# Feed-forward in three bf16 parts, DMA transposes for row maxima and activations, softmax sums through DRAM, and a re-budgeted SBUF and step schedule

A Trainium2 kernel in Tile, reviewed for correctness before it was run.

## The reference

~~~python
import numpy as np
import jax
import jax.numpy as jnp
def _softmax(x, axis=-1):
    return jax.nn.softmax(x, axis=axis)
def _gelu(x):
    return jax.nn.gelu(x, approximate=True)
def _silu(x):
    return jax.nn.silu(x)
def _sigmoid(x):
    return jax.nn.sigmoid(x)
def _layernorm(x, axis=-1, eps=1e-05):
    m = jnp.mean(x, axis=axis, keepdims=True)
    v = jnp.var(x, axis=axis, keepdims=True)
    return (x - m) / jnp.sqrt(v + eps)
def _scatter_add(tgt, idx, src, axis=0):
    return tgt.at[idx].add(src)
def _segment_sum(src, seg, n):
    return jax.ops.segment_sum(src, seg, n)
kernel_name = 'mk_seq_postln_d1_jaxref_r2_810fc7'
def setup_inputs(seed: int=0):
    np.random.seed(seed)
    _w = jnp.asarray
    def _L0_attn_setup():
        import jax, jax.numpy as jnp
        import numpy as np
        NUM_HEADS = 16
        key = jax.random.key(seed)
        kx, kq, kk, kv = jax.random.split(key, 4)
        N, S, D = (2, 2048, 512)
        scale = 1.0 / np.sqrt(D)
        x = jax.random.normal(kx, (N, S, D), dtype=jnp.float32)
        Wq = jax.random.normal(kq, (D, D), dtype=jnp.float32) * scale
        Wk = jax.random.normal(kk, (D, D), dtype=jnp.float32) * scale
        Wv = jax.random.normal(kv, (D, D), dtype=jnp.float32) * scale
        return {'x': x, 'Wq': Wq, 'Wk': Wk, 'Wv': Wv}
    _L0_attn_in = _L0_attn_setup()
    def _L0_ffn_setup():
        import jax, jax.numpy as jnp
        import numpy as np
        MAX_VAL = 100.0
        key = jax.random.key(seed)
        k1, k2, k3 = jax.random.split(key, 3)
        B, S, D_IN, D_OUT = (4, 4096, 512, 512)
        x = jax.random.normal(k1, (B, S, D_IN), dtype=jnp.float32)
        weights = jax.random.normal(k2, (D_OUT, D_IN), dtype=jnp.float32)
        scale = jnp.ones((D_OUT,), dtype=jnp.float32)
        bias = jax.random.normal(k3, (D_OUT,), dtype=jnp.float32)
        return {'x': x, 'weights': weights, 'scale': scale, 'bias': bias}
    _L0_ffn_in = _L0_ffn_setup()
    _d = {'L0_attn_x': _L0_attn_in['x'], 'L0_attn_Wq': _L0_attn_in['Wq'], 'L0_attn_Wk': _L0_attn_in['Wk'], 'L0_attn_Wv': _L0_attn_in['Wv'], 'L0_ffn_weights': _L0_ffn_in['weights'], 'L0_ffn_scale': _L0_ffn_in['scale'], 'L0_ffn_bias': _L0_ffn_in['bias']}
    _x0 = _d['L0_attn_x']
    _d['L0_attn_x'] = jax.random.normal(jax.random.fold_in(jax.random.key(seed), 1), (4, 2048, 512), dtype=_x0.dtype)
    del _x0
    return _d
def reference(L0_attn_x, L0_attn_Wq, L0_attn_Wk, L0_attn_Wv, L0_ffn_weights, L0_ffn_scale, L0_ffn_bias):
    def _L0_attn_ref(x, Wq, Wk, Wv):
        import jax, jax.numpy as jnp
        import numpy as np
        NUM_HEADS = 16
        N, S, D = x.shape
        H = NUM_HEADS
        hd = D // H
        q = (x @ Wq.T).reshape(N, S, H, hd).transpose(0, 2, 1, 3)
        k = (x @ Wk.T).reshape(N, S, H, hd).transpose(0, 2, 1, 3)
        v = (x @ Wv.T).reshape(N, S, H, hd).transpose(0, 2, 1, 3)
        energy = jnp.einsum('nhqd,nhkd->nhqk', q, k)
        attn = jax.nn.softmax(energy / jnp.sqrt(jnp.float32(hd)), axis=3)
        out = jnp.einsum('nhql,nhld->nhqd', attn, v)
        return out.transpose(0, 2, 1, 3).reshape(N, S, D)
    def _L0_ffn_ref(x, weights, scale, bias):
        import jax, jax.numpy as jnp
        import numpy as np
        MAX_VAL = 100.0
        w = (weights >= 0.0).astype(x.dtype) * 2.0 - 1.0
        y = jnp.einsum('bsi,oi->bso', x, w)
        y = y * scale + bias
        y = jnp.clip(y, -MAX_VAL, MAX_VAL)
        return y
    x = L0_attn_x
    x = _layernorm(x + _L0_attn_ref(x, L0_attn_Wq, L0_attn_Wk, L0_attn_Wv), axis=-1)
    x = _layernorm(x + _L0_ffn_ref(x, L0_ffn_weights, L0_ffn_scale, L0_ffn_bias), axis=-1)
    return x
_drawn_inputs = setup_inputs
def setup_inputs(seed=0):
    import zlib
    import numpy as np
    out = dict(_drawn_inputs(seed))
    spreads = {'L0_ffn_scale': (1.0, 0.2)}
    factors = {}
    for name, (base, spread) in spreads.items():
        noise = np.random.default_rng([zlib.crc32(name.encode()), seed]).standard_normal(out[name].shape)
        drawn = base * np.exp(spread * noise) if base else spread * noise
        out[name] = jnp.asarray(drawn.astype(out[name].dtype))
    for name, factor in factors.items():
        out[name] = (out[name] * factor).astype(out[name].dtype)
    return out
~~~

## The kernel before

This version passed the check below.

~~~python
import math
from collections import defaultdict
from contextlib import ExitStack
import concourse.bass as bass
import concourse.tile as tile
from concourse import mybir
from concourse.bass import ds, ts
from concourse.masks import make_identity
from concourse._compat import with_exitstack
F32 = mybir.dt.float32
BF16 = mybir.dt.bfloat16
AF = mybir.ActivationFunctionType
ALU = mybir.AluOpType
AX = mybir.AxisListType
PSUM = bass.MemoryType.PSUM
@with_exitstack
def kernel_body(
    ctx: ExitStack,
    tc: tile.TileContext,
    x: bass.AP,
    wq: bass.AP,
    wk: bass.AP,
    wv: bass.AP,
    w_ffn: bass.AP,
    ffn_scale: bass.AP,
    ffn_bias: bass.AP,
    out: bass.AP,
):
    nc = tc.nc
    B, S, D = x.shape
    P = 128
    H = 16
    HD = D // H
    HG = 4
    NG = H // HG
    DC = D // P
    QB = 512
    NQB = S // QB
    NTQ = QB // P
    NT = S // P
    NKB = S // QB
    EPS = 1e-5
    MAX_VAL = 100.0
    SM_SCALE = 1.0 / math.sqrt(HD)
    STEPS = NQB * NT
    THIRDS = (0, 172, 344, D)
    LEAD = NT + 6
    ctx.enter_context(tc.manual_schedule())
    const = ctx.enter_context(tc.tile_pool(name="const", bufs=1))
    xpool = ctx.enter_context(tc.tile_pool(name="xpool", bufs=2))
    stage = ctx.enter_context(tc.tile_pool(name="stage", bufs=4))
    mpool = ctx.enter_context(tc.tile_pool(name="mpool", bufs=2))
    cpool = ctx.enter_context(tc.tile_pool(name="cpool", bufs=2))
    dram = ctx.enter_context(tc.tile_pool(name="dram", bufs=1, space=bass.MemoryType.DRAM))
    xtpool = ctx.enter_context(tc.tile_pool(name="xtpool", bufs=NQB))
    kpool = ctx.enter_context(tc.tile_pool(name="kpool", bufs=2))
    qpool = ctx.enter_context(tc.tile_pool(name="qpool", bufs=3))
    vpool = ctx.enter_context(tc.tile_pool(name="vpool", bufs=2))
    ppool = ctx.enter_context(tc.tile_pool(name="ppool", bufs=4))
    apool = ctx.enter_context(tc.tile_pool(name="apool", bufs=2))
    work = ctx.enter_context(tc.tile_pool(name="work", bufs=2))
    once = ctx.enter_context(tc.tile_pool(name="once", bufs=1))
    small = ctx.enter_context(tc.tile_pool(name="small", bufs=2))
    psum = ctx.enter_context(tc.tile_pool(name="psum", bufs=1, space=PSUM))
    ps = psum.tile([P, 8, QB], F32, name="ps")
    clock = {"PE": 0.0, "ACT": 0.0, "DVE": 0.0}
    free_at = [0.0] * 8
    form = [None]
    def take():
        i = min(range(8), key=lambda k: free_at[k])
        clock["PE"] = max(clock["PE"], free_at[i])
        free_at[i] = math.inf
        return i
    def runs(shape, us):
        clock["PE"] += us + (0.1 if form[0] != shape else 0.0)
        form[0] = shape
    def spend(engine, us, ready=0.0):
        clock[engine] = max(clock[engine], ready) + us
        return clock[engine]
    def give(i, engine, us):
        free_at[i] = spend(engine, us, clock["PE"] + 0.2) + 0.1
    def cols_of(i, a, b):
        return ps[:, i, : a * b].rearrange("p (a b) -> p a b", a=a)
    ident = const.tile([P, P], F32, name="ident")
    make_identity(nc, ident)
    ident_bf = const.tile([P, P], BF16, name="ident_bf")
    nc.vector.tensor_copy(ident_bf, ident)
    ones_bf = const.tile([P, P], BF16, name="ones_bf")
    nc.vector.memset(ones_bf, 1.0)
    ones = const.tile([P, HD], F32, name="ones")
    nc.vector.memset(ones, 1.0)
    power = const.tile([P, NTQ], F32, name="power")
    nc.vector.memset(power, -0.5)
    eps_t = const.tile([P, 1], F32, name="eps_t")
    nc.vector.memset(eps_t, EPS)
    split = [const.tile([P, NTQ, HG, HD], BF16, name=f"split{i}") for i in range(2)]
    for t in split:
        nc.gpsimd.memset(t, 0.0)
    def load_weight(w, name):
        if name == "ws":
            raw = xpool.tile([P, DC, D], F32, tag="xg", name="raw_ws")
        else:
            raw = ppool.tile([P, DC, D], F32, tag="p", name=f"raw_{name}")
        rows = w.rearrange("(c p) i -> p c i", p=P)
        for cols in [slice(0, D)] if name in ("wv", "ws") else [ts(ic, P) for ic in range(DC)]:
            nc.scalar.dma_start(out=raw[:, :, cols], in_=rows[:, :, cols])
        return raw
    wT = {}
    def transpose_weight(name, ic):
        if ic == 0:
            wT[name] = const.tile([P, DC, D], F32, name=f"{name}T")
        i = take()
        pt = cols_of(i, DC, P)
        for oc in range(DC):
            nc.tensor.transpose(pt[:, oc, :], raws[name][:, oc, ts(ic, P)], ident)
        runs("full", 0.44)
        nc.scalar.copy(wT[name][:, ic, :].rearrange("p (c o) -> p c o", c=DC), pt)
        give(i, "ACT", 0.6)
    def sign_weights():
        ws = raws["ws"]
        nc.gpsimd.tensor_scalar(ws, ws, 0.0, 2.0, ALU.is_ge, ALU.mult)
        for oc in range(DC):
            nc.gpsimd.tensor_scalar(
                ws[:, oc, :], ws[:, oc, :], 1.0, scale_t[:, oc : oc + 1], ALU.subtract, ALU.mult
            )
    raws = {n: load_weight(w, n) for n, w in (("wk", wk), ("wq", wq))}
    scale_t = const.tile([P, DC], F32, name="scale_t")
    bias_bc = const.tile([P, D], F32, name="bias_bc")
    def load_rest():
        for n, w in (("wv", wv), ("ws", w_ffn)):
            raws[n] = load_weight(w, n)
        nc.sync.dma_start(out=scale_t, in_=ffn_scale.rearrange("(c p) -> p c", p=P))
        nc.sync.dma_start(out=bias_bc, in_=ffn_bias.partition_broadcast(P))
    xT = {}
    xin = {}
    res = {}
    xg = {}
    xc = {}
    kT = {}
    qT = {}
    vv = {}
    negm = {}
    parts = {}
    acc = {}
    last_p = {}
    outs = {}
    rec = {}
    coming = [(b, g, j) for b in range(B) for g in range(NQB) for j in range(NTQ)]
    def load_x():
        if coming:
            b, g, j = coming.pop(0)
            xin[b, g, j] = stage.tile([P, D], F32, tag="xs", name="xs")
            nc.sync.dma_start(out=xin[b, g, j], in_=x[b, ds(g * QB + j * P, P), :])
    def transpose_x(b, g, j):
        if j == 0:
            xT[b, g] = xtpool.tile([P, DC, QB], F32, tag="xT", name=f"xT_{b}_{g}")
        xs = xin.pop((b, g, j))
        i = take()
        pt = cols_of(i, DC, P)
        for c in range(DC):
            nc.tensor.transpose(pt[:, c, :], xs[:, ts(c, P)], ident)
        runs("full", 0.44)
        nc.scalar.copy(xT[b, g][:, :, ts(j, P)], pt)
        give(i, "ACT", 0.6)
        load_x()
    def piece(lhs, rhs, dst):
        i = take()
        pp = ps[:, i, :P]
        for c in range(DC):
            nc.tensor.matmul(
                pp, lhsT=lhs(c), rhs=rhs(c), start=(c == 0), stop=(c == DC - 1)
            )
        runs("full", 0.89)
        nc.scalar.copy(dst, pp)
        give(i, "ACT", 0.27)
    def tokens(n, t):
        return lambda c: xT[n // NG, t // NTQ][:, c, ts(t % NTQ, P)]
    def weights(name, n):
        return lambda c: wT[name][:, c, ts(n % NG, P)]
    def project_k(n, t):
        if n not in kT:
            kT[n] = kpool.tile([P, S], F32, tag="kT", name="kT")
        piece(weights("wk", n), tokens(n, t), kT[n][:, ts(t, P)])
    def project_q(n, t):
        qb, j = divmod(t, NTQ)
        if (n, qb) not in qT:
            qT[n, qb] = qpool.tile([P, QB], F32, tag="qT", name="qT")
        piece(weights("wq", n), tokens(n, t), qT[n, qb][:, ts(j, P)])
    def project_v(n, t):
        if n not in vv:
            vv[n] = vpool.tile([P, NT, P], F32, tag="vv", name="vv")
        piece(tokens(n, t), weights("wv", n), vv[n][:, t, :])
    def max_unit(n, qb, u, between):
        qc, kb = divmod(u, NKB)
        if u == 0:
            parts[n, qb] = small.tile([P, NTQ, HG, NKB], F32, tag="part", name="part")
        part = parts[n, qb]
        if n == qb == 0:
            kb, qc = divmod(u, NTQ)
        banks = [take() for _ in range(HG)]
        for h in range(HG):
            rows = slice(h * HD, (h + 1) * HD)
            nc.tensor.matmul(
                ps[:, banks[h], :], lhsT=qT[n, qb][rows, ts(qc, P)],
                rhs=kT[n][rows, ts(kb, QB)], start=True, stop=True,
            )
        runs("rows", 0.86)
        def row_max(h, src):
            nc.vector.tensor_reduce(
                part[:, qc, h : h + 1, kb], src, AX.X, ALU.max, negate=True
            )
        for h in range(HG - 1):
            row_max(h, ps[:, banks[h], :])
            give(banks[h], "DVE", 0.6)
            if h == 0 and between is not None:
                max_parts(*between, banks[h])
                give(banks[h], "DVE", 1.25)
        moved = mpool.tile([P, QB], F32, tag="moved", name="moved")
        nc.scalar.copy(moved, ps[:, banks[-1], :])
        give(banks[-1], "ACT", 0.6)
        def later():
            row_max(HG - 1, moved)
            spend("DVE", 0.6, clock["ACT"])
        return later
    def max_parts(n, qb, i):
        part = parts.pop((n, qb))
        nm = cols_of(i, NTQ, HG)
        sp = split[qb % 2]
        nc.vector.tensor_reduce(nm, part, AX.X, ALU.min)
        nc.vector.tensor_copy(sp[:, :, :, 0], nm)
        nc.vector.tensor_tensor(nm, nm, sp[:, :, :, 0], ALU.subtract)
        nc.vector.tensor_copy(sp[:, :, :, 1], nm)
        nc.vector.tensor_tensor(sp[:, :, :, 2], nm, sp[:, :, :, 1], ALU.subtract)
    def max_rows(n, qb):
        sp = split[qb % 2]
        i = take()
        pt = ps[:, i, : QB // 2].bitcast(BF16)
        for qc in range(NTQ):
            nc.tensor.transpose(
                pt[:, ts(qc, P)], sp[:, qc, :, :].rearrange("p h d -> p (h d)"), ident_bf
            )
        negm[n, qb] = small.tile([P, QB], BF16, tag="negm", name="negm")
        runs("full", 0.23)
        nc.scalar.copy(negm[n, qb], pt)
        give(i, "ACT", 0.6)
    def is_last(n, qb):
        return n == B * NG - 1 and qb == NQB - 1
    def scores(n, qb, kc):
        banks = [take() for _ in range(HG)]
        for h in range(HG):
            rows = slice(h * HD, (h + 1) * HD)
            nc.tensor.matmul(
                ps[:, banks[h], :], lhsT=ones_bf[rows, :], rhs=negm[n, qb][rows, :],
                start=True, stop=False,
            )
        for h in range(HG):
            rows = slice(h * HD, (h + 1) * HD)
            nc.tensor.matmul(
                ps[:, banks[h], :], lhsT=kT[n][rows, ts(kc, P)], rhs=qT[n, qb][rows, :],
                start=False, stop=True,
            )
        runs("rows", 1.08)
        p = ppool.tile([P, HG, QB], F32, tag="p", name="p")
        for h in range(HG):
            nc.scalar.activation(p[:, h, :], ps[:, banks[h], :], AF.Exp, scale=SM_SCALE)
            give(banks[h], "ACT", 0.49)
        return p
    def weighted(pair):
        b = take()
        pb = ps[:, b, :]
        for i, (n, qb, kc, p) in enumerate(pair):
            for h in range(HG):
                cols = slice(h * HD, (h + 1) * HD)
                nc.tensor.matmul(
                    pb[cols, :], lhsT=vv[n][:, kc, cols], rhs=p[:, h, :],
                    start=(i == 0), stop=(i == 1),
                )
        runs("cols", 1.75)
        n, qb, kc, _ = pair[0]
        if is_last(n, qb) and kc >= NT // 2:
            last_sums(pair)
        if kc == 0:
            outs[n, qb] = once.tile([P, QB], F32, tag="oT", name="oT", bufs=2)
            nc.vector.tensor_copy(outs[n, qb], pb)
        else:
            nc.vector.tensor_tensor(outs[n, qb], pb, outs[n, qb], ALU.add)
        give(b, "DVE", 0.6)
    def add_up(n, qb, kc, p, before):
        if kc == 1:
            acc[n, qb] = apool.tile([P, HG, QB], F32, tag="acc", name="acc")
        if 0 < kc < (NT // 2 if is_last(n, qb) else NT - 1):
            a = acc[n, qb]
            nc.gpsimd.tensor_tensor(a, before if kc == 1 else a, p, ALU.add)
        if kc == NT - 1:
            last_p[n, qb] = p
    def ones_times(b, p, start, stop):
        for h in range(HG):
            nc.tensor.matmul(
                ps[h * HD : (h + 1) * HD, b, :], lhsT=ones, rhs=p[:, h, :],
                start=start, stop=stop,
            )
        runs("cols", 0.86)
    sums = []
    def last_sums(pair):
        for n, qb, kc, p in pair:
            if kc == NT // 2:
                sums.append(take())
            ones_times(sums[0], p, kc == NT // 2, kc == NT - 1)
            if kc == NT - 3:
                ones_times(sums[0], acc.pop((n, qb)), False, False)
    def denominators(n, qb):
        if is_last(n, qb):
            b = sums[0]
        else:
            b = take()
            ones_times(b, last_p.pop((n, qb)), True, False)
            ones_times(b, acc.pop((n, qb)), False, True)
        dT = once.tile([P, QB], F32, tag="dT", name="dT")
        nc.scalar.copy(dT, ps[:, b, :])
        give(b, "ACT", 0.6)
        acc[n, qb] = dT
    def turn_back(src):
        i = take()
        pt = cols_of(i, NTQ, P)
        for t in range(NTQ):
            nc.tensor.transpose(pt[:, t, :], src[:, ts(t, P)], ident)
        runs("full", 0.44)
        return i, pt.rearrange("p t (h r) -> p t h r", h=HG)
    def reciprocals(n, qb):
        i, pd = turn_back(acc.pop((n, qb)))
        rec[n, qb] = small.tile([P, NTQ, HG, 1], F32, tag="rec", name="rec")
        nc.vector.reciprocal(rec[n, qb], pd[:, :, :, 0:1])
        give(i, "DVE", 0.3)
    def load_columns(n, qb):
        b, g = divmod(n, NG)
        if n == B * NG - 1:
            return
        xc[n, qb] = cpool.tile([P, NTQ, P], F32, tag="xc", name="xc")
        nc.sync.dma_start(
            out=xc[n, qb],
            in_=x[b, ds(qb * QB, QB), ts(g, P)].rearrange("(j p) d -> p j d", p=P),
        )
    def add_attention(n, qb):
        b, g = divmod(n, NG)
        i, pt = turn_back(outs.pop((n, qb)))
        by = rec.pop((n, qb)).to_broadcast([P, NTQ, HG, HD])
        nc.vector.tensor_tensor(pt, pt, by, ALU.mult)
        last = n == B * NG - 1
        cols = xg[b, qb][:, :, ts(g, P)] if last else xc.pop((n, qb))
        heads = cols.rearrange("p t (h r) -> p t h r", h=HG)
        nc.vector.tensor_tensor(heads, pt, heads, ALU.add)
        give(i, "DVE", 1.25)
        if last:
            return
        if g == 0:
            res[b, qb] = dram.tile([QB, D], F32, tag=f"res{qb}", name=f"res_{b}_{qb}", bufs=2)
        nc.sync.dma_start(
            out=res[b, qb][:, ts(g, P)].rearrange("(j p) d -> p j d", p=P), in_=cols
        )
    class Finish:
        def __init__(self, b, g):
            self.b, self.g = b, g
            self.mv, self.rs, self.nb, self.nT, self.rows_rs = {}, {}, {}, {}, {}
        def load_last(self):
            rows = ds(self.g * QB, QB)
            t = xtpool.tile([P, NTQ, D], F32, tag="xT", name="xg_last")
            done = slice(0, (NG - 1) * P)
            nc.sync.dma_start(
                out=t[:, :, done],
                in_=res.pop((self.b, self.g))[:, done].rearrange("(j p) d -> p j d", p=P),
            )
            nc.sync.dma_start(
                out=t[:, :, done.stop :],
                in_=x[self.b, rows, done.stop :].rearrange("(j p) d -> p j d", p=P),
            )
            xg[self.b, self.g] = t
        def load(self):
            xg[self.b, self.g] = xpool.tile([P, NTQ, D], F32, tag="xg", name="xg")
            nc.sync.dma_start(
                out=xg[self.b, self.g],
                in_=res.pop((self.b, self.g)).rearrange("(j p) d -> p j d", p=P),
            )
        def row(self, j):
            return xg[self.b, self.g][:, j, :]
        def stats(self, i, j):
            if j == 0:
                self.mv[i] = small.tile([P, NTQ, 2], F32, tag=f"mv{i}", name="mv")
            st = small.tile([P, 6], F32, tag="st", name="st")
            nc.vector.bn_stats(st, self.row(j))
            nc.vector.bn_aggr(self.mv[i][:, j, :], st)
            spend("DVE", 0.85)
        def rstd(self, i, a=0, z=NTQ):
            ve = small.tile([P, z - a], F32, tag=f"ve{z - a}", name="ve")
            nc.scalar.activation(ve, self.mv[i][:, a:z, 1], AF.Identity, bias=eps_t)
            rs = small.tile([P, z - a], F32, tag=f"rs{i}{z - a}", name="rs", bufs=4 // (z - a) + 1)
            nc.gpsimd.tensor_tensor(rs, ve, power[:, a:z], ALU.pow)
            for j in range(a, z):
                self.rs[i, j] = rs[:, j - a : j - a + 1]
            self.rows_rs[i, a] = rs
        def shift(self, i, a=0, z=NTQ):
            neg = small.tile([P, z - a], F32, tag=f"neg{z - a}", name="neg")
            nc.scalar.activation(neg, self.rows_rs.pop((i, a)), AF.Identity, scale=-1.0)
            nb = small.tile([P, z - a], F32, tag=f"nb{i}{z - a}", name="nb", bufs=4 // (z - a) + 1)
            for j in range(a, z):
                self.nb[i, j] = nb[:, j - a : j - a + 1]
                nc.scalar.activation(
                    self.nb[i, j], self.mv[i][:, j, 0:1], AF.Identity,
                    scale=neg[:, j - a : j - a + 1],
                )
            spend("ACT", 0.25 + 0.2 * (z - a))
        def norm(self, i, j):
            nc.scalar.activation(
                self.row(j), self.row(j), AF.Identity,
                bias=self.nb[i, j], scale=self.rs[i, j],
            )
            spend("ACT", 0.8)
        def turn(self, j):
            i = take()
            pt = cols_of(i, DC, P)
            for c in range(DC):
                nc.tensor.transpose(pt[:, c, :], self.row(j)[:, ts(c, P)], ident)
            runs("full", 0.44)
            self.nT[j] = work.tile([P, DC, P], F32, tag="nT", name="nT", bufs=4)
            nc.scalar.copy(self.nT[j], pt)
            give(i, "ACT", 0.6)
        def ffn(self, j, third):
            cols = slice(0, D) if third is None else slice(THIRDS[third], THIRDS[third + 1])
            i = take()
            py = ps[:, i, : cols.stop - cols.start]
            for c in range(DC):
                nc.tensor.matmul(
                    py, lhsT=self.nT[j][:, c, :], rhs=wT["ws"][:, c, cols],
                    start=(c == 0), stop=(c == DC - 1),
                )
            runs("full", 6.8e-3 * (cols.stop - cols.start))
            nc.vector.tensor_tensor(py, py, bias_bc[:, cols], ALU.add)
            nc.vector.tensor_scalar(py, py, MAX_VAL, -MAX_VAL, ALU.min, ALU.max)
            dst = self.row(j)[:, cols]
            nc.vector.tensor_tensor(dst, dst, py, ALU.add)
            give(i, "DVE", 0.5 + 3.1e-3 * (cols.stop - cols.start))
        def store_tile(self, j):
            nc.sync.dma_start(
                out=out[self.b, ds(self.g * QB + j * P, P), :], in_=self.row(j)
            )
        def store(self):
            nc.sync.dma_start(
                out=out[self.b, ds(self.g * QB, QB), :].rearrange("(j p) d -> p j d", p=P),
                in_=xg.pop((self.b, self.g)),
            )
    N = B * NG
    total = N * STEPS
    ahead = {}
    behind = defaultdict(list)
    tasks = {"col": [], "small": [], "big": []}
    def at(step, f, *args):
        behind[step].append(lambda: f(*args))
    def task(kind, first, last, f, *args, after=None, gap=1):
        tasks[kind].append((last, first, len(tasks[kind]), f, args, after, gap))
        return kind, len(tasks[kind]) - 1
    def finish(b, qb, a, every, w, lag):
        f = Finish(b, qb)
        at(a, f.load)
        for j in range(NTQ):
            at(a + 2 + j, f.stats, 1, j)
        at(a + 6, f.rstd, 1)
        at(a + 7 + lag, f.shift, 1)
        for j in range(NTQ):
            t = a + 8 + lag + every * j
            at(t, f.norm, 1, j)
            turned = task("small", t + 1, t + 3, f.turn, j)
            for k in range(3):
                task("big", t + 2, t + w, f.ffn, j, k, after=turned)
            at(t + w, f.stats, 2, j)
        e = a + 9 + lag + every * (NTQ - 1) + w
        at(e, f.rstd, 2)
        at(e + 1 + lag, f.shift, 2)
        for j in range(NTQ):
            at(e + 2 + lag + j, f.norm, 2, j)
        at(e + 5 + lag, f.store)
    def finish_last(qb, last):
        f = Finish(B - 1, qb)
        at(last - 9, f.load_last)
        a = last + 7
        late = qb == NQB - 2
        for j in range(NTQ):
            at(a + j // 2, f.stats, 1, j)
        at(a + 2, f.rstd, 1)
        at(a + 4, f.shift, 1)
        ffns = []
        for j in range(NTQ):
            t = a + 5 + (j if late else 2 * j)
            by = t + 6
            at(t, f.norm, 1, j)
            if late:
                by = total + (-1, 1, 4, 5)[j]
            turned = task("small", t + 1, t + 3, f.turn, j, after=ffns[j - 2] if j > 1 else None)
            for k in [None] if late else range(3):
                ffn = task("big", by if late else t + 2, by, f.ffn, j, k, after=turned)
            ffns.append(ffn)
            at(by + late, f.stats, 2, j)
        e = total + 7 if late else a + 18
        at(e, f.rstd, 2)
        at(e + 2, f.shift, 2)
        for j in range(NTQ):
            at(e + 3 + j, f.norm, 2, j)
        at(e + 7, f.store)
    def finish_end(qb, last):
        f = Finish(B - 1, qb)
        at(last - 9, f.load_last)
        for j in range(NTQ + 1):
            if j < NTQ:
                at(total + 3, f.stats, 1, j)
                at(total + 3, f.rstd, 1, j, j + 1)
            if j:
                at(total + 3, f.shift, 1, j - 1, j)
                at(total + 3, f.norm, 1, j - 1)
        for j in range(NTQ):
            t = total + (6, 6, 7, 8)[j]
            turned = task("small", t, t, f.turn, j)
            t = total + 7 + j
            task("big", t, t, f.ffn, j, None, after=turned)
            at(t, f.stats, 2, j)
            at(t, f.rstd, 2, j, j + 1)
            at(t + 1, f.shift, 2, j, j + 1)
            at(t + 1, f.norm, 2, j)
            at(t + 1, f.store_tile, j)
    turned = {}
    start = -LEAD - 5
    for ic in range(DC):
        task("small", -10, -2, transpose_weight, "wv", ic)
        task("small", 4, 60, transpose_weight, "ws", ic)
    at(-LEAD - 2, load_rest)
    at(-8, sign_weights)
    for n in range(N):
        b, g = divmod(n, NG)
        s0 = n * STEPS
        ready = [s0 - STEPS + 1] * NQB
        for i in range(NQB):
            if g:
                break
            first = start if n == 0 else s0 - STEPS + (2, 10, 20, 31)[i]
            last = -LEAD + NTQ * i - (2 if i else 6) if n == 0 else first + (12, 12, 11, 8)[i]
            for j in range(NTQ):
                turned[b, i, j] = task("small", first, last, transpose_x, b, i, j)
            ready[i] = first
        for t in range(NT):
            i, j = divmod(t, NTQ)
            free = s0 - STEPS + 1 if n else start
            task("big", max(free, ready[i]), s0 - LEAD - 1 + i * (1 if n else NTQ),
                 project_k, n, t, after=turned[b, i, j])
            last = s0 + NT * i - LEAD + NTQ * j - 1
            if n == 0 and i == 0:
                last = -LEAD - 1 + j
            if g == NG - 1:
                last = min(last, s0 + (0, 9, 19, 30)[i])
            task("big", max(s0 + NT * (i - 2), start), last, project_q, n, t,
                 after=turned[b, i, j])
            last = s0 + t
            if g == NG - 1:
                last = min(last, s0 + (0, 9, 19, 30)[i])
            task("big", max(s0 - STEPS + 2, ready[i], -6), last, project_v, n, t,
                 after=turned[b, i, j])
        for qb in range(NQB):
            first = s0 + NT * qb
            last = first + NT - 1
            ahead[first - 5] = n, qb
            task("small", first - 3, first - 3, max_rows, n, qb)
            at(last + 2, load_columns, n, qb)
            w = 0 if n == N - 1 else 6
            d = last + 2 if is_last(n, qb) else last + 3
            t = task("col", d, d + w, denominators, n, qb)
            t = task("small", d + 1, d + 1 + w, reciprocals, n, qb, after=t)
            e = d + 2 if is_last(n, qb) else d + 3
            task("small", d + 2, e + w, add_attention, n, qb, after=t)
            if g == NG - 1:
                if b < B - 1:
                    every = 13 if b < B - 2 else 11
                    finish(b, qb, (b + 1) * NG * STEPS + qb * (5 * every - 1), every, every, 3)
                else:
                    (finish_end if is_last(n, qb) else finish_last)(qb, last)
    def on_vector(t):
        return t[3].__name__ == "ffn"
    def plan(quota=None):
        gone = {kind: set() for kind in tasks}
        done, steps, used = {}, defaultdict(list), defaultdict(int)
        def may(kind, s):
            some = (t for t in tasks[kind] if t[1] <= s and t[2] not in gone[kind])
            return [t for t in some if t[5] is None or done.get(t[5], s) + t[6] <= s]
        s = start
        while any(len(gone[kind]) < len(tasks[kind]) for kind in tasks):
            middle = 0 <= s < total
            soon = s + 2 if 0 <= s + 1 < total else s + 1
            group, at_n = divmod(s, STEPS)
            if not middle:
                most = {"col": 1, "small": 1, "big": 1}
            elif s % 2:
                most = {"small": 1, "big": 2}
            else:
                most = {"col": 1}
            heavy = s in ahead
            for kind in most:
                some = sorted(may(kind, s))
                must = [t for t in some if t[0] < soon]
                can = [t for t in some if t[0] >= soon]
                k = most[kind]
                if kind == "small" and middle and len(some) > 3:
                    k = 2
                if kind == "big" and s < 0 and len(some) > 1 and some[1][0] <= s + 4:
                    k = 2
                if kind == "big" and middle:
                    if quota is not None and not heavy:
                        k = max(1, min(k, -(-quota[group] * (at_n + 1) // STEPS) - used[group]))
                    thirds = [t for t in can if on_vector(t)]
                    can = [t for t in can if not on_vector(t)]
                    if thirds and not can:
                        can = thirds[:1]
                    elif thirds and k == 2 and not heavy and not any(map(on_vector, must)):
                        can = thirds[:1] + can
                picked = must + can[: max(0, k - len(must))]
                for t in sorted(picked, key=lambda t: not on_vector(t)):
                    gone[kind].add(t[2])
                    done[kind, t[2]] = s
                    steps[s].append(t)
                    used[group] += kind == "big"
                    heavy = heavy or t[3] is add_attention
            s += 1
        return steps, used
    for _ in range(4):
        load_x()
    for name in ("wk", "wq"):
        for ic in range(DC):
            transpose_weight(name, ic)
    _, used = plan()
    chosen, _ = plan(used)
    held = []
    before = None
    s = start
    while s <= max(*chosen, *behind):
        now = None
        if 0 <= s < total:
            n, at_n = divmod(s, STEPS)
            qb, kc = divmod(at_n, NT)
            now = (n, qb, kc, scores(n, qb, kc))
        fillers = chosen[s]
        if s < 0:
            for t in fillers:
                t[3](*t[4])
        later = None
        if 0 <= s + LEAD < total:
            n, at_n = divmod(s + LEAD, STEPS)
            later = max_unit(n, *divmod(at_n, NT), ahead.get(s))
        elif s in ahead:
            i = take()
            max_parts(*ahead[s], i)
            give(i, "DVE", 1.25)
        if s == total:
            weighted(held)
            held = []
        if s >= 0:
            for t in fillers:
                t[3](*t[4])
        if s % 2 == 0 and held:
            weighted(held)
            held = []
        if later is not None:
            later()
        if now is not None:
            add_up(*now, before)
            before = now[3]
            held.append(now)
        for f in behind[s]:
            f()
        s += 1
_INS = [
    "L0_attn_x",
    "L0_attn_Wq",
    "L0_attn_Wk",
    "L0_attn_Wv",
    "L0_ffn_weights",
    "L0_ffn_scale",
    "L0_ffn_bias",
]
_OUTS = [((4, 2048, 512), "float32")]
def kernel(**inputs):
    import numpy as _np
    import concourse.bacc as _bacc
    import concourse.tile as _tile
    from concourse import mybir as _mybir
    from concourse.bass_utils import run_bass_kernel_spmd as _run
    nc = _bacc.Bacc("TRN2", target_bir_lowering=False, num_devices=1)
    arrays, args = {}, []
    for name in _INS:
        a = _np.ascontiguousarray(inputs[name])
        arrays[f"in_{name}_dram"] = a
        args.append(nc.dram_tensor(f"in_{name}_dram", a.shape, _mybir.dt.from_np(a.dtype), kind="ExternalInput").ap())
    for i, (shape, dtype) in enumerate(_OUTS):
        dt = _mybir.dt.from_np(_np.dtype(dtype))
        args.append(nc.dram_tensor(f"out_{i}_dram", shape, dt, kind="ExternalOutput").ap())
    with _tile.TileContext(nc) as tc:
        kernel_body(tc, *args)
    r = _run(nc, [arrays], core_ids=[0])
    got = tuple(r.results[0][f"out_{i}_dram"] for i in range(len(_OUTS)))
    return got[0]
~~~

## The change

The change takes work off the tensor engine. The fp32 feed-forward matmul becomes three bf16 passes: the normalised row is split into high, middle and low parts, transposed by DMA, multiplied by exact ±1 weights, and scaled afterwards. Row maxima are also transposed by DMA, and softmax denominators are turned into columns through a small DRAM tile. Buffers are shared or shrunk to pay for the new tiles, and the last batch borrows idle key and value slots.

~~~diff
--- before.py
+++ after.py
@@ -47,9 +47,9 @@
     LEAD = NT + 6
     ctx.enter_context(tc.manual_schedule())
     const = ctx.enter_context(tc.tile_pool(name="const", bufs=1))
     xpool = ctx.enter_context(tc.tile_pool(name="xpool", bufs=2))
-    stage = ctx.enter_context(tc.tile_pool(name="stage", bufs=4))
+    stage = ctx.enter_context(tc.tile_pool(name="stage", bufs=3))
     mpool = ctx.enter_context(tc.tile_pool(name="mpool", bufs=2))
     cpool = ctx.enter_context(tc.tile_pool(name="cpool", bufs=2))
     dram = ctx.enter_context(tc.tile_pool(name="dram", bufs=1, space=bass.MemoryType.DRAM))
     xtpool = ctx.enter_context(tc.tile_pool(name="xtpool", bufs=NQB))
@@ -57,9 +57,9 @@
     qpool = ctx.enter_context(tc.tile_pool(name="qpool", bufs=3))
     vpool = ctx.enter_context(tc.tile_pool(name="vpool", bufs=2))
     ppool = ctx.enter_context(tc.tile_pool(name="ppool", bufs=4))
     apool = ctx.enter_context(tc.tile_pool(name="apool", bufs=2))
-    work = ctx.enter_context(tc.tile_pool(name="work", bufs=2))
+    work = ctx.enter_context(tc.tile_pool(name="work", bufs=1))
     once = ctx.enter_context(tc.tile_pool(name="once", bufs=1))
     small = ctx.enter_context(tc.tile_pool(name="small", bufs=2))
     psum = ctx.enter_context(tc.tile_pool(name="psum", bufs=1, space=PSUM))
     ps = psum.tile([P, 8, QB], F32, name="ps")
@@ -82,10 +82,8 @@
     def cols_of(i, a, b):
         return ps[:, i, : a * b].rearrange("p (a b) -> p a b", a=a)
     ident = const.tile([P, P], F32, name="ident")
     make_identity(nc, ident)
-    ident_bf = const.tile([P, P], BF16, name="ident_bf")
-    nc.vector.tensor_copy(ident_bf, ident)
     ones_bf = const.tile([P, P], BF16, name="ones_bf")
     nc.vector.memset(ones_bf, 1.0)
     ones = const.tile([P, HD], F32, name="ones")
     nc.vector.memset(ones, 1.0)
@@ -115,22 +113,24 @@
             nc.tensor.transpose(pt[:, oc, :], raws[name][:, oc, ts(ic, P)], ident)
         runs("full", 0.44)
         nc.scalar.copy(wT[name][:, ic, :].rearrange("p (c o) -> p c o", c=DC), pt)
         give(i, "ACT", 0.6)
-    def sign_weights():
-        ws = raws["ws"]
-        nc.gpsimd.tensor_scalar(ws, ws, 0.0, 2.0, ALU.is_ge, ALU.mult)
-        for oc in range(DC):
-            nc.gpsimd.tensor_scalar(
-                ws[:, oc, :], ws[:, oc, :], 1.0, scale_t[:, oc : oc + 1], ALU.subtract, ALU.mult
-            )
+    def sign_weights(ic, k):
+        w = wT["ws"][:, ic, :]
+        if k == 0:
+            nc.vector.tensor_scalar(w, w, 0.0, 2.0, ALU.is_ge, ALU.mult)
+        elif k == 1:
+            nc.vector.tensor_scalar(ws_bf[:, ic, :], w, 1.0, None, ALU.subtract)
+        else:
+            nc.vector.tensor_tensor(w, ws_bf[:, ic, :], scale_bc, ALU.mult)
     raws = {n: load_weight(w, n) for n, w in (("wk", wk), ("wq", wq))}
-    scale_t = const.tile([P, DC], F32, name="scale_t")
+    ws_bf = const.tile([P, DC, D], BF16, name="ws_bf")
+    scale_bc = const.tile([P, D], F32, name="scale_bc")
     bias_bc = const.tile([P, D], F32, name="bias_bc")
     def load_rest():
         for n, w in (("wv", wv), ("ws", w_ffn)):
             raws[n] = load_weight(w, n)
-        nc.sync.dma_start(out=scale_t, in_=ffn_scale.rearrange("(c p) -> p c", p=P))
+        nc.sync.dma_start(out=scale_bc, in_=ffn_scale.partition_broadcast(P))
         nc.sync.dma_start(out=bias_bc, in_=ffn_bias.partition_broadcast(P))
     xT = {}
     xin = {}
     res = {}
@@ -144,8 +144,9 @@
     acc = {}
     last_p = {}
     outs = {}
     rec = {}
+    sums_of = {}
     coming = [(b, g, j) for b in range(B) for g in range(NQB) for j in range(NTQ)]
     def load_x():
         if coming:
             b, g, j = coming.pop(0)
@@ -230,20 +231,13 @@
         nc.vector.tensor_copy(sp[:, :, :, 0], nm)
         nc.vector.tensor_tensor(nm, nm, sp[:, :, :, 0], ALU.subtract)
         nc.vector.tensor_copy(sp[:, :, :, 1], nm)
         nc.vector.tensor_tensor(sp[:, :, :, 2], nm, sp[:, :, :, 1], ALU.subtract)
-    def max_rows(n, qb):
-        sp = split[qb % 2]
-        i = take()
-        pt = ps[:, i, : QB // 2].bitcast(BF16)
-        for qc in range(NTQ):
-            nc.tensor.transpose(
-                pt[:, ts(qc, P)], sp[:, qc, :, :].rearrange("p h d -> p (h d)"), ident_bf
-            )
         negm[n, qb] = small.tile([P, QB], BF16, tag="negm", name="negm")
-        runs("full", 0.23)
-        nc.scalar.copy(negm[n, qb], pt)
-        give(i, "ACT", 0.6)
+        nc.sync.dma_start_transpose(
+            out=negm[n, qb].rearrange("p (t q) -> p t q", t=NTQ),
+            in_=sp.rearrange("p t h d -> p (t h d)"),
+        )
     def is_last(n, qb):
         return n == B * NG - 1 and qb == NQB - 1
     def scores(n, qb, kc):
         banks = [take() for _ in range(HG)]
@@ -313,25 +307,45 @@
             b = sums[0]
         else:
             b = take()
             ones_times(b, last_p.pop((n, qb)), True, False)
-            ones_times(b, acc.pop((n, qb)), False, True)
-        dT = once.tile([P, QB], F32, tag="dT", name="dT")
+            whole = acc.pop((n, qb))
+            ones_times(b, whole, False, True)
+        if is_last(n, qb):
+            dT = mpool.tile([P, QB], F32, tag="moved", name="dT")
+        else:
+            dT = whole[:, 0, :]
         nc.scalar.copy(dT, ps[:, b, :])
         give(b, "ACT", 0.6)
         acc[n, qb] = dT
+        if not is_last(n, qb):
+            columns_of_sums(n, qb)
+            at(step[0] + 2, reciprocals, n, qb)
     def turn_back(src):
         i = take()
         pt = cols_of(i, NTQ, P)
         for t in range(NTQ):
             nc.tensor.transpose(pt[:, t, :], src[:, ts(t, P)], ident)
         runs("full", 0.44)
         return i, pt.rearrange("p t (h r) -> p t h r", h=HG)
+    def columns_of_sums(n, qb):
+        dT = acc.pop((n, qb))
+        rows = dram.tile([HG, QB], F32, tag="sums", name="sums", bufs=2)
+        nc.sync.dma_start(out=rows, in_=dT.rearrange("(h r) q -> h r q", h=HG)[:, 0, :])
+        sums_of[n, qb] = small.tile([P, HG * NTQ], F32, tag="sums", name="sums")
+        with nc.allow_non_contiguous_dma(reason="2048 single sums"):
+            nc.sync.dma_start(
+                out=sums_of[n, qb], in_=rows.rearrange("h (t p) -> p (h t)", p=P)
+            )
     def reciprocals(n, qb):
-        i, pd = turn_back(acc.pop((n, qb)))
         rec[n, qb] = small.tile([P, NTQ, HG, 1], F32, tag="rec", name="rec")
-        nc.vector.reciprocal(rec[n, qb], pd[:, :, :, 0:1])
-        give(i, "DVE", 0.3)
+        if is_last(n, qb):
+            i, pd = turn_back(acc.pop((n, qb)))
+            nc.vector.reciprocal(rec[n, qb], pd[:, :, :, 0:1])
+            give(i, "DVE", 0.3)
+        else:
+            by_head = sums_of.pop((n, qb)).rearrange("p (h t) -> p t h", h=HG)
+            nc.vector.reciprocal(rec[n, qb][:, :, :, 0], by_head)
     def load_columns(n, qb):
         b, g = divmod(n, NG)
         if n == B * NG - 1:
             return
@@ -360,8 +374,10 @@
     class Finish:
         def __init__(self, b, g):
             self.b, self.g = b, g
             self.mv, self.rs, self.nb, self.nT, self.rows_rs = {}, {}, {}, {}, {}
+            self.parts, self.left, self.room = {}, {}, None
+            self.y, self.y_room = {}, None
         def load_last(self):
             rows = ds(self.g * QB, QB)
             t = xtpool.tile([P, NTQ, D], F32, tag="xT", name="xg_last")
             done = slice(0, (NG - 1) * P)
@@ -413,32 +429,82 @@
                 self.row(j), self.row(j), AF.Identity,
                 bias=self.nb[i, j], scale=self.rs[i, j],
             )
             spend("ACT", 0.8)
+        def part_high(self, j):
+            self.parts[j] = work.tile([P, 3, D], BF16, tag="parts", name="parts")
+            nc.scalar.copy(self.parts[j][:, 0, :], self.row(j))
+            spend("ACT", 0.6)
+        def less_high(self, j):
+            self.left[j] = work.tile([P, D], F32, tag="left", name="left")
+            nc.vector.tensor_tensor(
+                self.left[j], self.row(j), self.parts[j][:, 0, :], ALU.subtract
+            )
+            spend("DVE", 0.6)
+        def part_middle(self, j):
+            nc.scalar.copy(self.parts[j][:, 1, :], self.left[j])
+            spend("ACT", 0.6)
+        def part_low(self, j):
+            parts = self.parts.pop(j)
+            nc.vector.tensor_tensor(
+                parts[:, 2, :], self.left.pop(j), parts[:, 1, :], ALU.subtract
+            )
+            spend("DVE", 0.6)
+            if self.room is None:
+                self.nT[j] = work.tile([P, 3 * DC, P], BF16, tag="nT", name="nT")
+            else:
+                self.nT[j] = self.room[j]
+            nc.sync.dma_start_transpose(
+                out=self.nT[j], in_=parts.rearrange("p k d -> p (k d)")
+            )
         def turn(self, j):
+            if j == 0:
+                self.room = xpool.tile([P, NTQ, D], F32, tag="xg", name="nT_last")
             i = take()
             pt = cols_of(i, DC, P)
             for c in range(DC):
                 nc.tensor.transpose(pt[:, c, :], self.row(j)[:, ts(c, P)], ident)
             runs("full", 0.44)
-            self.nT[j] = work.tile([P, DC, P], F32, tag="nT", name="nT", bufs=4)
+            self.nT[j] = self.room[:, j, :].rearrange("p (c q) -> p c q", c=DC)
             nc.scalar.copy(self.nT[j], pt)
             give(i, "ACT", 0.6)
-        def ffn(self, j, third):
-            cols = slice(0, D) if third is None else slice(THIRDS[third], THIRDS[third + 1])
+        def times_weights(self, j, w, cols, us):
             i = take()
             py = ps[:, i, : cols.stop - cols.start]
-            for c in range(DC):
+            blocks = self.nT[j].shape[1]
+            for c in range(blocks):
                 nc.tensor.matmul(
-                    py, lhsT=self.nT[j][:, c, :], rhs=wT["ws"][:, c, cols],
-                    start=(c == 0), stop=(c == DC - 1),
+                    py, lhsT=self.nT[j][:, c, :], rhs=w[:, c % DC, cols],
+                    start=(c == 0), stop=(c == blocks - 1),
                 )
-            runs("full", 6.8e-3 * (cols.stop - cols.start))
-            nc.vector.tensor_tensor(py, py, bias_bc[:, cols], ALU.add)
+            runs("full", us)
+            return i, py
+        def ffn(self, j, third):
+            cols = slice(THIRDS[third], THIRDS[third + 1])
+            i, py = self.times_weights(j, ws_bf, cols, 0.86)
+            if j not in self.y:
+                if self.y_room is None:
+                    self.y[j] = work.tile([P, D], F32, tag="left", name="y")
+                else:
+                    self.y[j] = self.y_room[j % 2]
+            nc.scalar.copy(self.y[j][:, cols], py)
+            give(i, "ACT", 0.3)
+        def scaled(self, j):
+            nc.vector.tensor_tensor(self.y[j], self.y[j], scale_bc, ALU.mult)
+            spend("DVE", 0.6)
+        def clipped(self, j):
+            nc.vector.tensor_tensor(self.y[j], self.y[j], bias_bc, ALU.add)
+            nc.vector.tensor_scalar(self.y[j], self.y[j], MAX_VAL, -MAX_VAL, ALU.min, ALU.max)
+            spend("DVE", 1.2)
+        def added(self, j):
+            nc.vector.tensor_tensor(self.row(j), self.row(j), self.y.pop(j), ALU.add)
+            spend("DVE", 0.6)
+        def ffn_whole(self, j):
+            i, py = self.times_weights(j, wT["ws"], slice(0, D), 3.45)
+            nc.vector.tensor_tensor(py, py, bias_bc, ALU.add)
             nc.vector.tensor_scalar(py, py, MAX_VAL, -MAX_VAL, ALU.min, ALU.max)
-            dst = self.row(j)[:, cols]
-            nc.vector.tensor_tensor(dst, dst, py, ALU.add)
-            give(i, "DVE", 0.5 + 3.1e-3 * (cols.stop - cols.start))
+            nc.vector.tensor_tensor(self.row(j), self.row(j), py, ALU.add)
+            give(i, "DVE", 2.1)
         def store_tile(self, j):
             nc.sync.dma_start(
                 out=out[self.b, ds(self.g * QB + j * P, P), :], in_=self.row(j)
             )
@@ -456,50 +522,82 @@
         behind[step].append(lambda: f(*args))
     def task(kind, first, last, f, *args, after=None, gap=1):
         tasks[kind].append((last, first, len(tasks[kind]), f, args, after, gap))
         return kind, len(tasks[kind]) - 1
-    def finish(b, qb, a, every, w, lag):
+    def parted(f, t, j):
+        at(t, f.norm, 1, j)
+        at(t + 2, f.part_high, j)
+        at(t + 3, f.less_high, j)
+        at(t + 4, f.part_middle, j)
+        at(t + 5, f.part_low, j)
+    def finish(b, qb, a, every):
         f = Finish(b, qb)
         at(a, f.load)
         for j in range(NTQ):
-            at(a + 2 + j, f.stats, 1, j)
-        at(a + 6, f.rstd, 1)
-        at(a + 7 + lag, f.shift, 1)
+            at(a + 2 + 2 * j, f.stats, 1, j)
+        at(a + 8, f.rstd, 1)
+        at(a + 12, f.shift, 1)
         for j in range(NTQ):
-            t = a + 8 + lag + every * j
-            at(t, f.norm, 1, j)
-            turned = task("small", t + 1, t + 3, f.turn, j)
+            t = a + 13 + every * j
+            parted(f, t, j)
+            by = t + every - 1
             for k in range(3):
-                task("big", t + 2, t + w, f.ffn, j, k, after=turned)
-            at(t + w, f.stats, 2, j)
-        e = a + 9 + lag + every * (NTQ - 1) + w
+                task("big", t + 7, by, f.ffn, j, k)
+            at(by, f.scaled, j)
+            at(by + 2, f.clipped, j)
+            at(by + 3, f.added, j)
+            at(by + 4, f.stats, 2, j)
+        e = by + 4
         at(e, f.rstd, 2)
-        at(e + 1 + lag, f.shift, 2)
+        at(e + 4, f.shift, 2)
         for j in range(NTQ):
-            at(e + 2 + lag + j, f.norm, 2, j)
-        at(e + 5 + lag, f.store)
+            at(e + 5 + 2 * j, f.norm, 2, j)
+        at(e + 12, f.store)
+    rooms, y_rooms = [], []
+    def make_rooms():
+        for pool, shape, tag in ((kpool, [P, S], "kT"), (vpool, [P, NT, P], "vv")):
+            t = pool.tile(shape, F32, tag=tag, name="room")
+            t = (t if tag == "kT" else t.rearrange("p t d -> p (t d)")).bitcast(BF16)
+            y_rooms.append(t[:, 6 * D : 8 * D].bitcast(F32))
+            for i in range(2):
+                rooms.append(
+                    t[:, i * 3 * D : (i + 1) * 3 * D].rearrange("p (k q) -> p k q", q=P)
+                )
     def finish_last(qb, last):
         f = Finish(B - 1, qb)
         at(last - 9, f.load_last)
         a = last + 7
         late = qb == NQB - 2
+        if not late:
+            f.room, f.y_room = rooms, y_rooms
+        if qb == 0:
+            at(a, make_rooms)
         for j in range(NTQ):
             at(a + j // 2, f.stats, 1, j)
         at(a + 2, f.rstd, 1)
         at(a + 4, f.shift, 1)
-        ffns = []
         for j in range(NTQ):
-            t = a + 5 + (j if late else 2 * j)
-            by = t + 6
-            at(t, f.norm, 1, j)
             if late:
+                t = a + 5 + j
+                at(t, f.norm, 1, j)
                 by = total + (-1, 1, 4, 5)[j]
-            turned = task("small", t + 1, t + 3, f.turn, j, after=ffns[j - 2] if j > 1 else None)
-            for k in [None] if late else range(3):
-                ffn = task("big", by if late else t + 2, by, f.ffn, j, k, after=turned)
-            ffns.append(ffn)
+                ready = task("small", t + 1, t + 3, f.turn, j)
+                task("big", by, by, f.ffn_whole, j, after=ready)
+            else:
+                t = a + 5 + 3 * j
+                by = t + 6
+                at(t, f.norm, 1, j)
+                at(t, f.part_high, j)
+                at(t + 1, f.less_high, j)
+                at(t + 1, f.part_middle, j)
+                at(t + 2, f.part_low, j)
+                for k in range(3):
+                    task("big", t + 4, by, f.ffn, j, k)
+                at(by, f.scaled, j)
+                at(by, f.clipped, j)
+                at(by, f.added, j)
             at(by + late, f.stats, 2, j)
-        e = total + 7 if late else a + 18
+        e = total + 7 if late else by + 1
         at(e, f.rstd, 2)
         at(e + 2, f.shift, 2)
         for j in range(NTQ):
             at(e + 3 + j, f.norm, 2, j)
@@ -517,9 +615,9 @@
         for j in range(NTQ):
             t = total + (6, 6, 7, 8)[j]
             turned = task("small", t, t, f.turn, j)
             t = total + 7 + j
-            task("big", t, t, f.ffn, j, None, after=turned)
+            task("big", t, t, f.ffn_whole, j, after=turned)
             at(t, f.stats, 2, j)
             at(t, f.rstd, 2, j, j + 1)
             at(t + 1, f.shift, 2, j, j + 1)
             at(t + 1, f.norm, 2, j)
@@ -529,9 +627,11 @@
     for ic in range(DC):
         task("small", -10, -2, transpose_weight, "wv", ic)
         task("small", 4, 60, transpose_weight, "ws", ic)
     at(-LEAD - 2, load_rest)
-    at(-8, sign_weights)
+    for ic in range(DC):
+        for k in range(3):
+            at(80 + 6 * ic + 2 * k, sign_weights, ic, k)
     for n in range(N):
         b, g = divmod(n, NG)
         s0 = n * STEPS
         ready = [s0 - STEPS + 1] * NQB
@@ -563,24 +663,23 @@
         for qb in range(NQB):
             first = s0 + NT * qb
             last = first + NT - 1
             ahead[first - 5] = n, qb
-            task("small", first - 3, first - 3, max_rows, n, qb)
             at(last + 2, load_columns, n, qb)
             w = 0 if n == N - 1 else 6
             d = last + 2 if is_last(n, qb) else last + 3
             t = task("col", d, d + w, denominators, n, qb)
-            t = task("small", d + 1, d + 1 + w, reciprocals, n, qb, after=t)
-            e = d + 2 if is_last(n, qb) else d + 3
-            task("small", d + 2, e + w, add_attention, n, qb, after=t)
+            if is_last(n, qb):
+                t = task("small", d + 1, d + 1, reciprocals, n, qb, after=t)
+                task("small", d + 2, d + 2, add_attention, n, qb, after=t)
+            else:
+                task("small", d + 3, d + 4 + w, add_attention, n, qb, after=t, gap=3)
             if g == NG - 1:
                 if b < B - 1:
-                    every = 13 if b < B - 2 else 11
-                    finish(b, qb, (b + 1) * NG * STEPS + qb * (5 * every - 1), every, every, 3)
+                    every = 12 if b < B - 2 else 10
+                    finish(b, qb, (b + 1) * NG * STEPS - 5 + 5 * every * qb, every)
                 else:
                     (finish_end if is_last(n, qb) else finish_last)(qb, last)
-    def on_vector(t):
-        return t[3].__name__ == "ffn"
     def plan(quota=None):
         gone = {kind: set() for kind in tasks}
         done, steps, used = {}, defaultdict(list), defaultdict(int)
         def may(kind, s):
@@ -609,24 +708,18 @@
                     k = 2
                 if kind == "big" and middle:
                     if quota is not None and not heavy:
                         k = max(1, min(k, -(-quota[group] * (at_n + 1) // STEPS) - used[group]))
-                    thirds = [t for t in can if on_vector(t)]
-                    can = [t for t in can if not on_vector(t)]
-                    if thirds and not can:
-                        can = thirds[:1]
-                    elif thirds and k == 2 and not heavy and not any(map(on_vector, must)):
-                        can = thirds[:1] + can
                 picked = must + can[: max(0, k - len(must))]
-                for t in sorted(picked, key=lambda t: not on_vector(t)):
+                for t in picked:
                     gone[kind].add(t[2])
                     done[kind, t[2]] = s
                     steps[s].append(t)
                     used[group] += kind == "big"
                     heavy = heavy or t[3] is add_attention
             s += 1
         return steps, used
-    for _ in range(4):
+    for _ in range(3):
         load_x()
     for name in ("wk", "wq"):
         for ic in range(DC):
             transpose_weight(name, ic)
@@ -634,9 +727,11 @@
     chosen, _ = plan(used)
     held = []
     before = None
     s = start
+    step = [start]
     while s <= max(*chosen, *behind):
+        step[0] = s
         now = None
         if 0 <= s < total:
             n, at_n = divmod(s, STEPS)
             qb, kc = divmod(at_n, NT)
~~~

## The check

The check is the build for the chip, then a run in the instruction-level simulator with its race detector on. The run must end, and the outputs must be finite and agree with the reference within bounds. The ways it can end:

A. it passes
B. a data race: two accesses to the same memory (SBUF, PSUM or DRAM) that nothing orders, a PSUM bank conflict among them
C. a semaphore race: a wait that different increments can meet, or an increment or clear that is not ordered with a wait and can change what the wait sees
D. deadlock or hang: instructions wait on each other for ever, whether the build finds the cycle, the simulator stops, or the run times out
E. NaN or inf turns up in an output or on the way
F. wrong values: finite, but they differ from the reference by more than the check allows
G. a read of memory that was never written or still holds another tile's data, or an access out of bounds
H. the build refuses the kernel: no space, an operand or instruction that the hardware rules do not allow, or a check of the builder such as low-precision accumulation
I. the chip stops the program with an error

## The review, before the run

**Single-buffered `work` (deadlock risk).** `left` and `y` share tag "left" with one slot.
- In `finish`, with t = a+13+every·j, `left` is written at t+3 and last read in `part_low` at t+5. `y` is first written by an `ffn` at t+7 or later.
- `y` is last read by `added` at by+3 = t+every+2. The next `left` is written at t+every+3, one step later.
- `parts` is read by its DMA at t+5 and rewritten at t+every+2.
- `nT` is last read by `by` = t+every-1 and rewritten at t+every+5.
- `by` is odd, and `must` forces every `ffn` by that step, before `behind[by]` runs `scaled`.
- Across finishes (every=12), `added` of j=3 is at a+63 and the next `less_high` at a+76. For every=10 these are a+55 and a+66.

**Last batch.** `make_rooms` runs at step 982. kT[14] is last read at 959 and vv[14] at 960, so both slots are free.
- Each 8192-byte tile gives two 3072-byte rooms and one 2048-byte y, all disjoint.
- Deadlines 993, 996, 999 and 1002 for qb=0 precede the rewrites for qb=1, which start at 1005.
- `y_room[j % 2]` is drained at `by`, before j+2 writes it.
- `rooms` is assigned empty but filled by reference before use.
- `nT_last` takes "xg" slots at about 1021 and 1030. The last earlier user is stored at 981.

**Other slots.**
- xg: store at a+76, slot reused at a+120. For every=10 these are a+68 and a+100.
- `oT`: add_attention is at most first+28, and the third tile comes at first+34.
- `acc` now also holds dT, in program until first+18; its slot is needed at first+33.
- `p`: `denominators` at last+3 still frees p(last) before the fifth tile.
- stage with 3 slots: transposes are taken in load order, and each reloads after its own read.
- `negm`: the tile from two blocks back is last read 12 steps before the new write.

**Denominators.** `dT = whole[:, 0, :]` is written by ACT after the PE has read `whole`; the PSUM dependency orders the two.
- Rows 0, 32, 64 and 96 go to DRAM. The leading dimension carries the partition step, so the DMA partition rule holds.
- The read back, `"h (t p) -> p (h t)"`, merges to stride 128, count 16. `"p (h t) -> p t h"` then matches `rec[p, t, h]`.
- The DRAM tile is a pool tile like `res`, so the write-to-read order is tracked.
- `reciprocals` runs at d+2. `gap=3` keeps `add_attention` at d+3 or later, including n=15, where the deadline is d+4.

**Transposes.** All are issued from `nc.sync`, so there is one crossbar stream. They are 2-byte, on 128 partitions, with aligned SBUF destinations.
- For `negm`, block t, column q receives `sp[q, t*128+p]`, which the old PE version produced.
- For `nT`, block k·4+c pairs with `w[:, c % DC, cols]`.
- The split tiles are fully written: zeros by memset, three columns by DVE.
- This three-dimensional output form is the place that deserves the least trust, because nothing else in the kernel uses it.

**Numerics.** Three bf16 parts hold about 24 bits, ±1 is exact, and accumulation is fp32. `y*scale+bias`, clip and add match the reference. `ffn_whole` uses `wT["ws"]` already multiplied by `scale_bc`, which lies along the output axis as it should. Signs are computed at steps 80–102, after the transposes due by 60 and before first use after 251.

**Space.** Const is about 43.9 KB. The total with `small` padded to 32 bytes is about 211,970 bytes, against about 208 KiB. It is tight but fits; one more 2 KiB buffer would not.

**PSUM.** Each new user takes a bank, writes, reads and gives it back. `ffn` reads on ACT, and `py` is at most 172 columns. The three thirds fill all 512 columns of `y`.

Late tasks: `turn` at 1021, 1023, 1024 and 1025 precedes `ffn_whole` at 1023, 1025, 1028 and 1029.

Chances: A 76%, B 3%, C 2%, D 5%, E 1%, F 4%, G 2%, H 6%, I 1%.

Forecast: A.

## The result

The version passed the check. It also gave the right result on a Trainium2 chip.

## Why

The version passed, so what is left to explain is why its tight places hold. Below, each slip is counted from the code and was not run; no run with a part left out is shown.

**One slot for `left` and `y`.** Both use tag "left" in `work`, which now has `bufs=1`.
- For one row, `less_high` is traced at t+3 and `part_low` reads `left` for the last time at t+5. The row's `ffn` tasks start at t+7 through `task("big", t + 7, by, f.ffn, j, k)`.
- `by` is odd, a step on which big tasks run, and the planner's `must` list forces all three thirds by that step. Fillers run before `behind[s]`, so `at(by, f.scaled, j)` sees a complete `y`.
- `added` reads `y` for the last time at by+3 = t+every+2. The next row's `less_high` comes at t+every+3.
- Two steps later for `added` would have been fatal. `less_high` of the next row, earlier in code, would wait for the slot held by `y`. The holder's last reader, `added`, would stand later on the same vector queue.

**Borrowed rooms.** `make_rooms` runs at step 982.
- `kT[14]` is last read at step 959 and `vv[14]` at step 960, and no later group asks for those slots.
- Each 8192-byte tile holds two rooms of 3072 bytes and one `y` of 2048 bytes. `t[:, 6 * D : 8 * D]` starts where the second room ends.
- The first block's rooms are done by 993, 996, 999 and 1002. The second block rewrites room 0 at 1005 and the others at 1008, 1011 and 1014.

**Sums through DRAM.** `columns_of_sums` is traced inside `denominators`. `at(step[0] + 2, reciprocals, n, qb)` sets `rec`, and `add_attention` carries `gap=3`.
- In the middle, `denominators` runs on even steps and `add_attention` on odd ones, so three steps is the first legal distance beyond the reciprocal.
- `denominators` is the one column task ready at its first step d, so the planner takes it there, and the first step d+3 of `add_attention` already gives this distance; `gap=3` states the same rule as a dependency. With a first step of d+1 and the default gap of 1, `rec.pop((n, qb))` could come before `rec` was set, a Python error while tracing.
- `rows` is a pool tile of the DRAM pool, as `res` already was. The clean race check agrees that its write and read are ordered.

**Layouts.** The "(h t)" columns from the DRAM read are turned by `"p (h t) -> p t h"` to match `rec[p, t, h]`. The `nT` blocks run part by part, and `w[:, c % DC, cols]` picks the matching weight block. A swapped axis in either would have given finite wrong values.

**DMA transposes.** Both `negm` and `nT` depend on the three-dimensional output form. The check and the chip run show that it is accepted and puts the blocks where the readers expect them. All of these transposes are issued from `nc.sync`, one stream.

**Numerics.** The first part is the rounded value and each later part is the rounded remainder left by the parts before it, so three bf16 parts carry about 24 bits. The weights in `ws_bf` are exactly ±1, and twelve matmuls add up in fp32 PSUM. The scale is applied afterwards, or sits in `wT["ws"]` for `ffn_whole`. Dropping the low part would have left about 16 bits; whether the bounds would still hold is not settled.

**Space.** The three tags of `work` take 3072 + 2048 + 3072 = 8192 bytes, the same as the four old `nT` buffers. The new `ws_bf` and `scale_bc` take 6144 bytes, of which the fourth `stage` slot and the removed `dT` give back 4096. By the review's total, about 1 KB is left of 208 KiB. With `work` at `bufs=2`, 8192 bytes more would not have fitted. The allocator's own figure is not shown.

The evidence does not settle how much slack each step distance has, nor whether another input seed was tried.

## On a chip

A simulator pass does not by itself prove crossbar transposes safe: the Trainium skill (DMA: Bandwidth & Descriptors) states that two transposing streams in flight together can corrupt both outputs without an error, and nothing shown says whether the simulator models that. The code issues every DMA transpose from `nc.sync`, and the chip gave the right result; how many runs or inputs that covers is not shown.

## The review in hindsight

The forecast was right. The deciding step was the slot count for the single-buffered pool: "`y` is last read by `added` at by+3 = t+every+2. The next `left` is written at t+every+3, one step later." It was carried across finishes in steps counted from `a` for both values of `every`, and it was joined to the planner's `must` rule, which forces all thirds by step `by`, before `scaled`.

The same method closed the borrowed rooms, the `acc` slot that now holds dT and the late tail, and the byte total closed the space question.

The place named as least trusted, the three-dimensional transpose output, could not be closed from the kernel's own lines, since nothing else used the form. The review said so and kept 6% for a refusal by the build. That was fair; the run settled it.

One small gap: the review checks that the `split` tiles are fully written, but gives no reuse distance for them now that a DMA reads them. The same tile is next written two query blocks, 32 steps, later, so nothing was at stake.

## What to carry to other kernels

When a change cuts a pool to one slot or lets two values share a tag under `manual_schedule`, list the steps of first write and last use for each trip and check that every last use is traced before the first write that needs its slot, under each schedule parameter. When tiles are borrowed from finished work, check the last reader of the old owner and the byte ranges of all views. When a value takes a detour through DRAM or a DMA transpose, follow one index through each rearrange to its reader, and check that all crossbar transposes share one stream or that the later stream waits for the earlier stream's full completion.
